# A change to a kernel

A Trainium2 kernel in raw Bass. Each change is traced through the code before it is run; then its result is given, and at the end why.

## The inputs

The reference program's inputs, by name, type and shape:

~~~text
x: float32 [2, 2048, 512]
ctx_1024: float32 [2, 77, 512]
L0_attn_W_in: float32 [1552, 512]
L0_attn_conv_w: float32 [1536, 4]
L0_attn_conv_b: float32 [1536]
L0_attn_A_param: float32 [16]
L0_attn_dt_bias: float32 [16]
L0_attn_W_out: float32 [512, 512]
L0_xattn_q_w: float32 [512, 512]
L0_xattn_q_b: float32 [512]
L0_xattn_k_w: float32 [512, 512]
L0_xattn_k_b: float32 [512]
L0_xattn_v_w: float32 [512, 512]
L0_xattn_v_b: float32 [512]
L0_xattn_o_w: float32 [512, 512]
L0_xattn_o_b: float32 [512]
L0_ffn_slot_query: float32 [1, 16, 512]
L0_ffn_d_Wq: float32 [512, 512]
L0_ffn_d_Wk: float32 [512, 512]
L0_ffn_d_Wv: float32 [512, 512]
L0_ffn_d_Wo: float32 [512, 512]
L0_ffn_d_bq: float32 [512]
L0_ffn_d_bk: float32 [512]
L0_ffn_d_bv: float32 [512]
L0_ffn_d_bo: float32 [512]
L0_ffn_c_Wq: float32 [512, 512]
L0_ffn_c_Wk: float32 [512, 512]
L0_ffn_c_Wv: float32 [512, 512]
L0_ffn_c_Wo: float32 [512, 512]
L0_ffn_c_bq: float32 [512]
L0_ffn_c_bk: float32 [512]
L0_ffn_c_bv: float32 [512]
L0_ffn_c_bo: float32 [512]
L0_ffn_e_ln_g: float32 [16, 512]
L0_ffn_e_ln_b: float32 [16, 512]
L0_ffn_e_W1: float32 [16, 512, 2048]
L0_ffn_e_b1: float32 [16, 2048]
L0_ffn_e_Wg: float32 [16, 512, 2048]
L0_ffn_e_bg: float32 [16, 2048]
L0_ffn_e_W2: float32 [16, 2048, 512]
L0_ffn_e_b2: float32 [16, 512]
~~~

## The kernel

This version passes the check below. Parts that the changes do not touch are left out, as marked.

~~~python
from contextlib import ExitStack
import concourse.bass as bass
import concourse.mybir as mybir
F32 = mybir.dt.float32
ALU = mybir.AluOpType
ACT = mybir.ActivationFunctionType
AX = mybir.AxisListType
P = 128
BATCH, SEQ, D = 2, 2048, 512
TOKENS = BATCH * SEQ
TILES = TOKENS // P
CHUNKS = SEQ // P
KC = D // P
# ... lines 14 to 32 left out
FQ = F // 4
# ... lines 34 to 48 left out
class Stage:
# ... lines 50 to 72 left out
    def sems(self, *names):
        return {n: self.sem(n) for n in names}
# ... lines 75 to 98 left out
MIXER_SEMS = ("zeros", "halo_zeros", "proj_done", "proj_out", "halo_done", "tap_done", "conv_step", "convCB", "prod_done", "convX_step", "convX",
# ... lines 100 to 105 left out
def project_pair(nc, pe, hold, q, bank):
# ... lines 107 to 110 left out
    for i, m in enumerate(PAIRS[q % NP]):
# ... lines 112 to 115 left out
def take_pair(nc, act, hold, q, bank):
# ... lines 117 to 127 left out
    for i in range(2):
        last = nc.scalar.activation(conv[:, m0 + i, :], bank[:, i * BT:(i + 1) * BT], ACT.Identity, bias=convb[:, m0 + i:m0 + i + 1], scale=taps[:, m0 + i, HALO:TAPS])
# ... lines 130 to 144 left out
def add_taps(nc, pool, hold, q):
# ... lines 146 to 148 left out
    pool.wait_ge(s["proj_out"], q + 1)
    pool.wait_ge(s["prod_done"], n)
    for k in range(HALO):
        if k:
            pool.wait_ge(s["convX_step"], 2 * (n - 1) + k)
        last = nc.gpsimd.tensor_tensor(conv, conv, product[:, k, :, :], ALU.add)
        last.then_inc(s["convX_step"] if k < HALO - 1 else s["convX"], 1)
def convolve(nc, dve, hold, q):
    s, b, taps = hold["mix"], q // NP, hold["taps"]
    m0, n = PAIRS[q % NP][0], cb_pairs(q)
    proj, conv = hold["proj"][b % 2], hold["conv"][b % 2]
    dve.wait_ge(s["proj_out"], q + 1)
    dve.wait_ge(s["halo_done"], halo_steps(q))
    if b == 0:
        dve.wait_ge(s["halo_zeros"], 1)
    for k in range(HALO):
        if k:
            dve.wait_ge(s["conv_step"], 2 * (n - 1) + k)
        for i in range(2):
            last = nc.vector.scalar_tensor_tensor(conv[:, m0 + i, :], proj[:, m0 + i, k:k + BT], taps[:, m0 + i, k:k + 1],
                                                  conv[:, m0 + i, :], ALU.mult, ALU.add)
        last.then_inc(s["conv_step"] if k < HALO - 1 else s["convCB"], 1)
def tables_stage(nc, io, hold):
    with Stage(nc, "tab", hold["arena"], PROJ0_AT) as st:
        wdt = st.sb("wdt", [P, KC, HD])
        xblk = [st.sb(f"xblk{i}", [P, SEQ]) for i in range(3)]
        bias = st.sb("bias", [P, 1])
        apar = st.sb("apar", [P, 1])
        zabs = st.sb("zabs", [P, BATCH, 512])
        zrelu = st.sb("zrelu", [P, BATCH, 512])
        zexp = zln = zabs
        arow = zrelu
        atok = st.sb("atok", [P, BATCH, CHUNKS, HEADS])
        carry = st.sb("carry", [P, BATCH, CHUNKS, HEADS])
        carry2 = st.sb("carry2", [P, BATCH, CHUNKS, HEADS])
        cum = st.sb("cum", [P, BATCH, CHUNKS, HEADS])
        neg = st.sb("neg", [P, BATCH, CHUNKS, HEADS])
        pos = st.sb("pos", [P, BATCH, CHUNKS, HEADS])
        cume = st.sb("cume", [P, BATCH, CHUNKS, HEADS])
        norm = st.sb("norm", [P, CHUNKS, HEADS])
        rnorm = st.sb("rnorm", [P, CHUNKS, HEADS])
        tri = st.sb("tri", [P, P])
        ones = st.sb("ones", [P, P])
        wk = shaped(hold["z"][:].rearrange("p b m d -> p (b m d)"), [P, KC, D])
        rate = st.sb("rate", [P, BATCH, CHUNKS, HEADS])
        rateT = st.sb("rateT", [P, 2 * BATCH, P])
        wv = st.sb("wv", [P, KC, D])
        wq, wkT = hold["q_w"], hold["o_w"]
        spare = Place(hold["space"], hold["rows_at"], hold["rows_at"] + 2048)
        ctxT = spare.sb([P, KC, BATCH * CTX])
        kb = st.sb("kb", [P, GROUPS])
        qb = st.sb("qb", [P, GROUPS])
        bk = st.sb("bk", [P, GROUPS])
        vb = st.sb("vb", [CTX, D])
        vtok = hold["v"]
        slotT = st.sb("slotT", [P, KC, SLOTS])
        sqbd = spare.sb([P, GROUPS, HG, SLOTS])
# ... lines 206 to 213 stand in the diff
        win_in = [st.sem(f"win_in{i}") for i in range(3)]
        QB = SEQ // 512
        def small_loads(act):
            act.wait_ge(s["zeros"], 3)
            for q in range(QB):
                act.dma_start(bias[HD * q:HD * q + HEADS, :], io["dt_bias"].rearrange("(h o) -> h o", o=1)).then_inc(s["small"], 16)
                act.dma_start(apar[HD * q:HD * q + HEADS, :], io["A_param"].rearrange("(h o) -> h o", o=1)).then_inc(s["small"], 16)
        SMALL_AP = 2 * QB * 16
        with nc.Block() as block:
            @block.sync
            def _(sp):
                def token_rows(i):
                    b, k = i // KC, i % KC
                    if i >= 3:
                        sp.wait_ge(s["blk_used"], i - 2)
                    sp.dma_start(xblk[i % 3][:], io["xT"][k * P:(k + 1) * P, b * SEQ:(b + 1) * SEQ]).then_inc(blk_in[i % 3], 16)
                def weights_in(dst, src, sem):
                    sp.dma_start(dst[:], src.rearrange("(k p) n -> p k n", p=P)).then_inc(sem, 16)
                def projection_weights(i):
                    n = (2, 0, 1)[i] * D
                    sp.dma_start(hold["win"][:, :, n:n + D], io["WinT"][:, n:n + D].rearrange("(k p) n -> p k n", p=P)).then_inc(win_in[i], 16)
                def mixer_tokens(b):
# ... lines 236 to 242 stand in the diff
                sp.dma_start(wdt[:, :, 0:HEADS], io["WinT"][:, CONV:].rearrange("(k p) n -> p k n", p=P)).then_inc(s["wdt_in"], 16)
                token_rows(0)
                token_rows(1)
                sp.dma_start(hold["taps"][:], io["conv_w"]).then_inc(s["taps_in"], 16)
                sp.dma_start(hold["convb"][:], io["conv_b"]).then_inc(s["taps_in"], 16)
                weights_in(wv, io["v_w"], s["vw_in"])
                token_rows(2)
                sp.dma_start(vb[:], broadcast(io["v_b"].rearrange("(o n) -> o n", o=1), [CTX, D])).then_inc(s["vb_in"], 16)
                for i in range(3, 2 * KC):
                    token_rows(i)
                projection_weights(1)
                projection_weights(2)
                sp.dma_start(slotT[:], io["slotT"].rearrange("(k p) n -> p k n", p=P)).then_inc(s["slot_in"], 16)
                for dst, src in ((qb, io["d_bq"]), (bk, io["d_bk"])):
                    sp.dma_start(dst[:], src).then_inc(s["slot_in"], 16)
                weights_in(wq, io["d_Wq"], s["qw_in"])
                weights_in(wkT, io["d_WkT"], s["kT_in"])
                mixer_tokens(1)
                weights_in(hold["wout"], io["WoutT"], hold["mixer_in"])
                sp.wait_ge(s["rates_out"], 1)
                for b in range(BATCH):
                    for i in range(2):
                        sp.dma_start(io["rates"].rearrange("(i c b g) t -> i b c g t", i=2, b=BATCH, g=GROUPS)[i, b], rateT[:, 2 * b + i, :]).then_inc(s["rates_stored"], 16)
                sp.wait_ge(s["rates_stored"], 16 * 2 * BATCH)
                sp.wait_ge(hold["mixer_in"], 16)
            @block.gpsimd
            def _(pool):
                nc.gpsimd.memset(wdt[:], 0.0).then_inc(s["zeros"], 1)
                nc.gpsimd.memset(bias[:], 0.0).then_inc(s["zeros"], 1)
                nc.gpsimd.memset(apar[:], 0.0).then_inc(s["zeros"], 1)
                nc.gpsimd.memset(hold["ident"][:], 0.0).then_inc(s["zeros"], 1)
                nc.gpsimd.memset(tri[:], 1.0).then_inc(s["zeros"], 1)
                nc.gpsimd.memset(ones[:], 1.0).then_inc(s["zeros"], 1)
                nc.gpsimd.memset(hold["mask"][:], 0.0).then_inc(s["zeros"], 1)
                pool.wait_ge(s["zeros"], 7)
                nc.gpsimd.affine_select(out=hold["ident"][:], in_=hold["ident"][:], compare_op=ALU.not_equal, fill=1.0, base=0,
                                        pattern=[[-1, P]], channel_multiplier=1).then_inc(s["consts"], 1)
                nc.gpsimd.affine_select(out=tri[:], in_=tri[:], compare_op=ALU.is_ge, fill=0.0, base=0,
                                        pattern=[[1, P]], channel_multiplier=-1).then_inc(s["consts"], 1)
                nc.gpsimd.affine_select(out=hold["mask"][:], in_=hold["mask"][:], compare_op=ALU.is_ge, fill=NEG, base=0,
                                        pattern=[[-1, CTX]], channel_multiplier=1).then_inc(s["consts"], 1)
                nc.gpsimd.memset(sqbd[:], 0.0).then_inc(s["zeros"], 1)
                nc.gpsimd.memset(hold["proj"][0][:, :, 0:HALO], 0.0).then_inc(hold["mix"]["halo_zeros"], 1)
                pool.wait_ge(s["consts"], 2)
                nc.gpsimd.tensor_copy(hold["tri"][:], tri[:]).then_inc(s["consts"], 1)
                for q in range(NX):
                    add_taps(nc, pool, hold, q)
            @block.tensor
            def _(pe):
                def step_sizes(i):
                    b, k = i // KC, i % KC
                    pe.wait_ge(blk_in[i % 3], 16 * (i // 3 + 1))
                    for q in range(QB):
# ... lines 296 to 303 stand in the diff
                            last = nc.tensor.matmul(bank[2 + g // 2][:, (g % 2) * 256:(g % 2) * 256 + BATCH * CTX], wk[:, k, g * P:(g + 1) * P],
                                                    ctxT[:, k, :], start=(k == 0), stop=(k == KC - 1))
                    last.then_inc(s["k_ready"], 1)
                def values(b):
                    pe.wait_ge(s["vw_in"], 16)
                    for k in range(KC):
                        last = nc.tensor.matmul(bank[4 + b][0:CTX, :], ctxT[:, k, b * CTX:(b + 1) * CTX], wv[:, k, :],
                                                start=(k == 0), stop=(k == KC - 1))
                    last.then_inc(s["v_ready"], 1)
# ... lines 313 to 325 stand in the diff
                step_sizes(0)
                step_sizes(1)
                values(0)
# ... lines 329 to 340 stand in the diff
                project(3)
                pe.wait_ge(s["exp_ready"], 1)
                pe.wait_ge(s["cum_ready"], 1)
# ... lines 344 to 350 stand in the diff
                    for k in range(KC):
# ... lines 352 to 357 stand in the diff
                    for i in range(2):
                        last = nc.tensor.transpose(RATES[:, (2 * b + i) * P:(2 * b + i + 1) * P], rate[:, b, i * 8:(i + 1) * 8, :], hold["ident"][:])
                last.then_inc(s["rates_turned"], 1)
                pe.wait_ge(s["kT_in"], 16)
                pe.wait_ge(s["sq_ready"], 1)
                pe.wait_ge(s["norm_steps"], 1)
                for k in range(KC):
                    for g in range(GROUPS):
                        last = nc.tensor.matmul(M1[k][:, g * HG * SLOTS:(g + 1) * HG * SLOTS], wkT[:, g, k * P:(k + 1) * P],
                                                sqbd[:, g, :, :], start=True, stop=True)
                    last.then_inc(s["m1_ready"], 1)
                pe.wait_ge(s["rates_out"], 1)
                for g in range(GROUPS):
                    half = (g % 2) * HG * SLOTS
                    last = nc.tensor.matmul(KBIAS[half:half + HG * SLOTS, g // 2:g // 2 + 1], sqbd[:, g, :, :], bk[:, g:g + 1],
                                            start=True, stop=True)
                last.then_inc(s["kbias_ready"], 1)
            @block.scalar
            def _(act):
                small_loads(act)
                act.wait_ge(s["small"], SMALL_AP)
                def take(q):
                    take_pair(nc, act, hold, q, PROJ[q % 2])
                    if q < NX:
                        weigh_taps(nc, act, hold, q)
                act.wait_ge(s["taps_in"], 2 * 16)
                take(0)
# ... lines 385 to 396 stand in the diff
                nc.scalar.activation(pos[:], cum[:], ACT.Exp).then_inc(s["exp_ready"], 1)
                act.wait_ge(s["exp_ready"], 1)
                nc.scalar.activation(hold["decay"][:], neg[:, 0, :, :], ACT.Copy).then_inc(s["tables_ready"], 1)
                for q in range(3, NP):
                    take(q)
                act.wait_ge(s["rates_turned"], 1)
                nc.scalar.activation(rateT[:].rearrange("p i t -> p (i t)"), RATES[:], ACT.Copy).then_inc(s["rates_out"], 1)
                for k in range(KC):
                    act.wait_ge(s["m1_ready"], k + 1)
                    nc.scalar.activation(hold["m1"][:, k, :], M1[k][:, 0:SROWS], ACT.Copy).then_inc(s["m1_done"], 1)
            def running_sums(dve, sums, carry, out, first, before):
                step = first
                for c in range(1, CHUNKS):
                    dve.wait_ge(s["carry_steps"], step)
                    nc.vector.tensor_tensor(carry[:, :, c, :], carry[:, :, c - 1, :],
                                            before.rearrange("p (b c h) -> p b c h", b=BATCH, c=CHUNKS)[:, :, c - 1, :],
                                            ALU.add).then_inc(s["carry_steps"], 1)
                    step += 1
                dve.wait_ge(s["carry_steps"], step)
                return nc.vector.tensor_tensor(out[:], sums.rearrange("p (b c h) -> p b c h", b=BATCH, c=CHUNKS), carry[:], ALU.add)
            @block.vector
            def _(dve):
# ... lines 419 to 424 stand in the diff
                    last = nc.vector.tensor_tensor(hold["k"][:, :, gs, :].rearrange("p b g s -> p g b s"),
                                                   bank[2 + i][:].rearrange("p (g r) -> p g r", g=2)[:, :, 0:BATCH * CTX].rearrange("p g (b s) -> p g b s", b=BATCH),
                                                   broadcast(kb[:, gs].unsqueeze(2).unsqueeze(3), [P, 2, BATCH, CTX]), ALU.add)
                last.then_inc(s["kbd_done"], 1)
                dve.wait_ge(s["vb_in"], 16)
                for b in range(BATCH):
# ... lines 431 to 442 stand in the diff
                running_sums(dve, bank[0][:], carry, cum, 1, bank[1][:]).then_inc(s["cum_ready"], 1)
                convolve(nc, dve, hold, NX)
                dve.wait_ge(s["sums2"], 1)
                running_sums(dve, bank[0][:], carry2, cume, CHUNKS, bank[1][:]).then_inc(s["norm_steps"], 1)
                def by_head(x):
                    return x.rearrange("p c (g h) -> p c g h", g=GROUPS)
                dve.wait_ge(s["exp_ready"], 2)
                dve.wait_ge(s["norm_steps"], 1)
                nc.vector.tensor_tensor(norm[:], pos[:, 1, :, :], cume[:, 1, :, :], ALU.mult).then_inc(s["norm_steps"], 1)
                nc.vector.reciprocal(rate[:, 0, :, :].rearrange("p c (h g) -> p c g h", g=GROUPS), by_head(cume[:, 0, :, :])).then_inc(s["tables_done"], 1)
                dve.wait_ge(s["norm_steps"], 2)
                nc.vector.reciprocal(rnorm[:], norm[:]).then_inc(s["norm_steps"], 1)
                dve.wait_ge(s["norm_steps"], 3)
                nc.vector.tensor_tensor(rate[:, 1, :, :].rearrange("p c (h g) -> p c g h", g=GROUPS), by_head(pos[:, 0, :, :]),
                                        by_head(rnorm[:]), ALU.mult).then_inc(s["tables_done"], 1)
                dve.wait_ge(s["q_ready"], 1)
                for h in range(HG):
                    r = slice(h * HD, (h + 1) * HD)
                    last = nc.vector.tensor_tensor(sqbd[r, :, h, :], bank[2][r, 0:GROUPS * SLOTS].rearrange("p (g q) -> p g q", g=GROUPS),
                                                   broadcast(qb[r, :].unsqueeze(2), [HD, GROUPS, SLOTS]), ALU.add)
                last.then_inc(s["sq_ready"], 1)
                for q in range(NX + 1, NP):
                    convolve(nc, dve, hold, q)
                dve.wait_ge(s["kbias_ready"], 1)
                nc.vector.tensor_scalar(hold["kbias"][:], KBIAS[:, 0:SM], SCALE, None, ALU.mult).then_inc(s["tables_done"], 1)
LN_STEPS = 14
MAGIC = 0x5F3759DF
def norm_factors(nc, dve, sem, first, x, stats):
    n = len(x)
    var, y, t = stats[:, 0:n, 8:9], stats[:, 0:n, 9:10], stats[:, 0:n, 10:11]
    INT = mybir.dt.int32
    for i in range(n):
        last = nc.vector.bn_stats(stats[:, i, 0:6], x[i])
    last.then_inc(sem, 1)
    dve.wait_ge(sem, first + 1)
    nc.vector.memset(var, EPS)
    for i in range(n):
        last = nc.vector.bn_aggr(stats[:, i, 6:8], stats[:, i, 0:6])
    last.then_inc(sem, 1)
    dve.wait_ge(sem, first + 2)
    nc.vector.tensor_tensor(var, var, stats[:, 0:n, 7:8], ALU.add).then_inc(sem, 1)
    dve.wait_ge(sem, first + 3)
    nc.vector.tensor_scalar(y.bitcast(INT), var.bitcast(INT), 1, None, ALU.logical_shift_right).then_inc(sem, 1)
    dve.wait_ge(sem, first + 4)
    nc.vector.tensor_scalar(y.bitcast(INT), y.bitcast(INT), -1.0, float(MAGIC), ALU.mult, ALU.add).then_inc(sem, 1)
    for i in range(3):
        dve.wait_ge(sem, first + 5 + 3 * i)
        nc.vector.tensor_tensor(t, y, y, ALU.mult).then_inc(sem, 1)
        dve.wait_ge(sem, first + 6 + 3 * i)
        nc.vector.scalar_tensor_tensor(t, t, -0.5, var, ALU.mult, ALU.mult).then_inc(sem, 1)
        dve.wait_ge(sem, first + 7 + 3 * i)
        last = nc.vector.scalar_tensor_tensor(y, t, 1.5, y, ALU.add, ALU.mult)
        last.then_inc(sem, 1)
    dve.wait_ge(sem, first + LN_STEPS)
COLUMN_STEPS = 11
def norm_column(nc, dve, sem, first, x, stats):
    var, y, t, half = stats[:, 0, 8:9], stats[:, 0, 9:10], stats[:, 0, 10:11], stats[:, 0, 12:13]
# ... lines 500 to 505 left out
    nc.vector.tensor_scalar(var, var, stats[:, 0, 7:8], None, ALU.add)
    nc.vector.tensor_scalar(half, stats[:, 0, 7:8], EPS, -0.5, ALU.add, ALU.mult).then_inc(sem, 1)
# ... lines 508 to 510 left out
    nc.vector.tensor_scalar(y.bitcast(INT), y.bitcast(INT), -1.0, float(MAGIC), ALU.mult, ALU.add).then_inc(sem, 1)
    for i in range(3):
        dve.wait_ge(sem, first + 5 + 2 * i)
        nc.vector.tensor_scalar(t, y, y, half, ALU.mult, ALU.mult).then_inc(sem, 1)
        dve.wait_ge(sem, first + 6 + 2 * i)
        nc.vector.tensor_scalar(y, t, 1.5, y, ALU.add, ALU.mult).then_inc(sem, 1)
    dve.wait_ge(sem, first + COLUMN_STEPS)
    return nc.vector.tensor_scalar(stats[:, 0, 11:12], stats[:, 0, 6:7], y, -1.0, ALU.mult, ALU.mult)
def layernorm(nc, dve, sem, first, x, stats, out):
    norm_factors(nc, dve, sem, first, x, stats)
    for i in range(len(x)):
        last = nc.vector.tensor_scalar(out[i], x[i], stats[:, i, 6:7], stats[:, i, 9:10], ALU.subtract, ALU.mult)
    return last
def mixer_parts(nc, io, hold, st):
# ... lines 525 to 535 left out
    bank, SC = hold["banks"], hold["score_banks"]
# ... lines 537 to 560 left out
    def project(pe, q):
        if q <= LAST_PAIR:
            project_pair(nc, pe, hold, q, PROJ[q % 2])
    def turn(pe, c):
# ... lines 565 to 568 left out
        if c < LAST:
            for g in range(GROUPS):
                last = nc.tensor.transpose(BTURN[:, g * P:(g + 1) * P], conv[:, 4 + g, at:at + P], hold["ident"][:])
# ... lines 572 to 574 left out
        for g in range(GROUPS):
            last = nc.tensor.transpose(XTURN[:, g * P:(g + 1) * P], conv[:, 8 + g, at:at + P], hold["ident"][:])
# ... lines 577 to 614 left out
    def take(act, q):
        if q <= LAST_PAIR:
            take_pair(nc, act, hold, q, PROJ[q % 2])
            if q % NP < NX:
                weigh_taps(nc, act, hold, q)
    def normalise(act, c):
# ... lines 621 to 623 left out
        for b in range(BATCH):
            last = nc.scalar.activation(x1[u][:, b, :], xr[u][:, b, :], ACT.Identity, bias=stats[u][:, b, 11:12], scale=stats[u][:, b, 9:10])
        last.then_inc(s["x1_done"], 1)
    def weigh_x(dve, c):
        dve.wait_ge(s["x_turned"], c + 1)
        wait_later(dve, s["y_done"], c)
        nc.vector.tensor_tensor(xs[:].rearrange("p (h d) -> p h d", h=HEADS), XTURN[:].rearrange("p (h d) -> p h d", h=HEADS),
                                broadcast(hold["decay"][:, c, :].unsqueeze(2), [P, HEADS, HD]), ALU.mult).then_inc(s["xs_done"], 1)
    def mask_scores(dve, c):
        dve.wait_ge(s["scores_done"], c + 1)
        for h in range(HG):
            nc.vector.tensor_tensor(scores[:, h, :, :], SCORE[h].rearrange("p (g l) -> p g l", g=GROUPS),
                                    broadcast(hold["tri"][:].unsqueeze(1), [P, GROUPS, P]), ALU.mult).then_inc(s["scores_masked"], 1)
    def advance_state(dve, c):
        dve.wait_ge(s["y_done"], c + 1)
        dve.wait_ge(s["state_done"], c + 1)
        for h in range(HG):
            r = slice(h * HD, (h + 1) * HD)
            last = nc.vector.tensor_tensor(state[r, :, r], STATE[r, :].rearrange("p (g q) -> p g q", g=GROUPS)[:, :, r], state[r, :, r], ALU.add)
        last.then_inc(s["state_added"], 1)
    def rate_outputs(dve, c):
# ... lines 645 to 647 left out
        for b in range(BATCH):
            nc.vector.tensor_tensor(yT[:, b, :], Y[:], rateT[c % 2][:, b * GROUPS:(b + 1) * GROUPS, :].rearrange("p g t -> p (g t)"), ALU.mult).then_inc(s["yT_done"], 1)
    def residual(dve, c):
# ... lines 651 to 653 left out
        for b in range(BATCH):
            dve.wait_ge(s["out_done"], 2 * c + b + 1)
            nc.vector.tensor_tensor(xr[u][:, b, :], outputs(c)[b], x_in[u][:, b, :], ALU.add).then_inc(s["res_done"], 1)
    def norm(dve, c):
# ... lines 658 to 661 left out
        nc.vector.scalar_tensor_tensor(stats[u][:, :, 11:12], stats[u][:, :, 6:7], -1.0, stats[u][:, :, 9:10], ALU.mult, ALU.mult).then_inc(s["stats_done"], 1)
    return dict(load_turned=load_turned, load_rates=load_rates, load_residual=load_residual, store=store, project=project, turn=turn, score=score,
                add_to_state=add_to_state, weigh_steps=weigh_steps, project_out=project_out, take_b=take_b, take=take, normalise=normalise,
# ... lines 665 to 689 left out
def cross_rows(nc, io, hold, ring, ring_in, st, first, slots):
# ... lines 691 to 719 left out
    s = st.sems("ob_in", "zeros", "mix_turned", "x1T_done", "q_done", "qT_done", "sc_done", "masked", "top_done", "shifted", "exp_done",
# ... lines 721 to 735 left out
    def turn_x1(pe, t, u, half):
# ... lines 737 to 741 left out
        for k in range(KC):
            last = nc.tensor.transpose(TOK[:, k * P:(k + 1) * P], x1[u][:, k * P:(k + 1) * P], hold["ident"][:])
# ... lines 744 to 763 left out
    def turn_probs(pe, t):
        pe.wait_ge(s["normed"], t + 1)
        for g in range(GROUPS):
            for h in range(HG):
                last = nc.tensor.transpose(SC[0:CTX, g, h * P:(h + 1) * P], pr[:, h * GROUPS + g, :], hold["ident"][:])
# ... lines 769 to 794 left out
    def turn_x2(pe, t, u):
# ... lines 796 to 799 left out
        for k in range(KC):
            last = nc.tensor.transpose(out[:, k * P:(k + 1) * P], x2[u][:, k * P:(k + 1) * P], hold["ident"][:])
# ... lines 802 to 810 left out
    def turn_slots(pe, t):
        pe.wait_ge(s["slot_exp"], t + 1)
        wait_later(pe, s["sp_prT_done"], t)
        for m in range(SM):
            last = nc.tensor.transpose(slot_bank(t)[:, SROWS + m * P:SROWS + (m + 1) * P], sp_pr[:, m, :], hold["ident"][:])
        last.then_inc(s["slot_turned"], 1)
    def weigh_tokens(pe, t, u):
        pe.wait_ge(s["sp_prT_done"], t + 1)
        for m, to in enumerate((TOK, TO)):
# ... lines 820 to 838 left out
    def slot_exponents(act, t):
# ... lines 840 to 845 left out
        for m in range(SM):
            last = nc.scalar.activation(sp_pr[:, m, :], slot_bank(t)[:, m * P:(m + 1) * P], ACT.Exp, bias=shift[:, m:m + 1], scale=SCALE,
# ... lines 848 to 854 left out
    def scale_rows(act, t, u, half):
# ... lines 856 to 858 left out
        nc.scalar.activation(x2[u][:], xr[:], ACT.Identity, bias=stats[:, 0, 11:12], scale=stats[:, 0, 9:10]).then_inc(s["x2_done"], 1)
# ... lines 860 to 867 left out
    def take_scores(dve, t, causal):
# ... lines 869 to 871 left out
        if causal:
            nc.vector.tensor_tensor(probs, src, broadcast(hold["mask"][:].unsqueeze(1).unsqueeze(2), [P, HG, GROUPS, CTX]), ALU.add).then_inc(s["masked"], 1)
# ... lines 874 to 879 left out
    def take_queries(dve, t):
        dve.wait_ge(s["q_done"], t + 1)
        wait_later(dve, s["sc_done"], t)
        nc.vector.tensor_tensor(qT[:], AV[:].rearrange("p (g t) -> p g t", g=GROUPS), broadcast(qbias[:].unsqueeze(2), [P, GROUPS, P]),
                                ALU.add).then_inc(s["qT_done"], 1)
    def slot_maxima(dve, t, b):
# ... lines 886 to 891 left out
        nc.vector.scalar_tensor_tensor(tile_top[:], tile_top[:], SCALE, hold["kbias"][:], ALU.mult, ALU.add).then_inc(s["slot_step"], 1)
# ... lines 893 to 899 left out
    def denominators(dve, t):
        dve.wait_ge(s["exp_done"], t + 1)
        nc.vector.tensor_reduce(den[:], pr[:], AX.X, ALU.add).then_inc(s["den_done"], 1)
# ... lines 903 to 905 left out
    def slot_sums(dve, t, b):
        st_sum = hold["sum"][:, b, :]
        dve.wait_ge(s["slot_exp"], t + 1)
        nc.vector.tensor_tensor(st_sum, st_sum, alpha_of(t)[:], ALU.mult).then_inc(s["slot_sum"], 1)
        dve.wait_ge(s["slot_sum"], 2 * t + 1)
        nc.vector.tensor_tensor(st_sum, st_sum, tile_sum[:], ALU.add).then_inc(s["slot_sum"], 1)
    def add_token(dve, t, b, m):
        z = hold["z"][:, b, m, :]
        dve.wait_ge(s["z_done"], 2 * t + m + 1)
        nc.vector.scalar_tensor_tensor(z, z, alpha_of(t)[:, m:m + 1], (TOK, TO)[m][:], ALU.mult, ALU.add).then_inc(s["z_added"], 1)
    def add_tokens(dve, t, b):
        if isinstance(t, int) and t == 0:
            dve.wait_ge(s["zeros"], 1)
        for m in range(SM):
            add_token(dve, t, b, m)
    def residual(dve, t, u):
# ... lines 922 to 924 left out
        nc.vector.tensor_tensor(xr[:], TO[:], x1b[u][:], ALU.add).then_inc(s["res_done"], 1)
# ... lines 926 to 928 left out
    def add_bias(pool, t, u, half):
        pool.wait_ge(x1_in[u], 16 * (half + 1))
        wait_later(pool, s["res_done"], t - 1)
        nc.gpsimd.tensor_tensor(x1b[u][:], x1[u][:], ob[:], ALU.add).then_inc(s["x1b_done"], 1)
    def normalise(pool, t):
        pool.wait_ge(s["rden_done"], t + 1)
        nc.gpsimd.tensor_tensor(pr[:], pr[:], broadcast(rden[:].unsqueeze(2), [P, HEADS, CTX]), ALU.mult).then_inc(s["normed"], 1)
# ... lines 936 to 954 left out
    with nc.Block() as block:
# ... lines 956 to 1001 left out
        def _(pe):
            pe.wait_ge(mix["zeros"], 1)
            first["project"](pe, NP)
            for c in range(END):
# ... lines 1006 to 1008 left out
                first["project"](pe, q)
                first["add_to_state"](pe, c)
                first["weigh_steps"](pe, c)
                first["project"](pe, q + 1)
                first["project_out"](pe, c)
                first["project"](pe, q + 2)
# ... lines 1015 to 1048 left out
            slots["keep_busy"](pe, 8)
# ... lines 1050 to 1053 left out
            slots["keep_busy"](pe, 6)
            turn_slots(pe, LAST)
            weigh_tokens(pe, LAST, 1)
            slots["keep_busy"](pe, 10)
# ... lines 1058 to 1060 left out
        def _(act):
            first["take"](act, NP)
            for c in range(END):
                q = 3 * c + NP + 1
                first["take_b"](act, c)
                first["take"](act, q)
                if c == END - 2:
                    first["take"](act, q + 1)
                if c:
                    first["normalise"](act, c - 1)
                if c != END - 2:
                    first["take"](act, q + 1)
                first["take"](act, q + 2)
# ... lines 1074 to 1112 left out
        def _(dve):
            nc.vector.memset(hold["top"][:], NEG)
            nc.vector.memset(hold["sum"][:], 0.0)
            dve.wait_ge(mix["zeros"], 1)
# ... lines 1117 to 1183 left out
        def _(pool):
            nc.gpsimd.memset(first["state"][:], 0.0).then_inc(mix["zeros"], 1)
# ... lines 1186 to 1191 left out
            def step(t, u, half, seq):
# ... lines 1193 to 1195 left out
                if isinstance(t, int) and t == 0:
                    pool.wait_ge(mix["res_done"], BATCH * CHUNKS)
                    nc.gpsimd.memset(hold["z"][:], 0.0).then_inc(s["zeros"], 1)
# ... lines 1199 to 1206 left out
def expert_parts(nc, io, hold, ring, ring_in, st):
# ... lines 1208 to 1226 left out
    bias = [d.sb([P, 2, FQ]) for i in range(2)]
# ... lines 1228 to 1242 left out
    y4, k4, v4 = bias[0][:, 0, :], up, gate
# ... lines 1244 to 1247 left out
    bank = [hold["score_banks"][:, i, :] for i in range(4)] + [AV, SLOT, TOK, TO]
    slot_w_in = hold["slot_w_in"]
    s = st.sems("dbv_in", "rows_in", "comb_w_in", "zeros", "consts", "rsum_done", "zn_done", "zn_turned", "znT_done", "ao_done", "aoT_done",
# ... lines 1251 to 1274 left out
    def expert(pe, e, u, half):
        pe.wait_ge(s["hm_done"], e + 1)
        wait_later(pe, s["silu_done"], 2 * e)
        for w in range(2):
# ... lines 1279 to 1289 left out
            for q in range(4):
                last = nc.tensor.matmul(bank[w][q * ROWS:(q + 1) * ROWS, :], pm[u][:, q, :], bias[u][:, w, :], start=False, stop=True)
# ... lines 1292 to 1294 left out
        for i in range(4):
            last = nc.tensor.transpose(bank[2][:, i * P:(i + 1) * P], gu[:].rearrange("r (p i) -> r i p", i=4)[:, i, :], hold["ident"][:])
# ... lines 1297 to 1309 left out
    def masked(dve, e, u):
        wait_later(dve, s["up_done"], 2 * e - 2)
        nc.vector.tensor_tensor(hm[u][:], hT[:], broadcast(pick[:, bass.ds(e, 1), :], [P, KC, ROWS]), ALU.mult)
        nc.vector.tensor_tensor(pm[u][:], quarter[:], broadcast(pick[:, bass.ds(e, 1), :], [P, 4, ROWS]), ALU.mult).then_inc(s["hm_done"], 1)
    def combine_up(dve, e):
        dve.wait_ge(s["silu_done"], 2 * e + 2)
        wait_later(dve, s["gu_turned"], e)
        nc.vector.tensor_tensor(gu[:], up[:], gate[:], ALU.mult).then_inc(s["gu_done"], 1)
# ... lines 1318 to 1367 left out
    def constants(pool):
        nc.gpsimd.memset(pick[:], 0.0).then_inc(s["zeros"], 1)
        nc.gpsimd.memset(fold[:], 0.0).then_inc(s["zeros"], 1)
        nc.gpsimd.memset(even[:], 0.0).then_inc(s["zeros"], 1)
        nc.gpsimd.memset(quarter[:], 0.0).then_inc(s["zeros"], 1)
        pool.wait_ge(s["zeros"], 4)
        nc.gpsimd.affine_select(out=quarter[:], in_=quarter[:], compare_op=ALU.not_equal, fill=1.0, base=0,
                                pattern=[[-1, 4], [0, ROWS]], channel_multiplier=1).then_inc(s["consts"], 1)
        p4 = pick[:].rearrange("p e (b r) -> p e b r", b=BATCH)
        nc.gpsimd.affine_select(out=p4, in_=p4, compare_op=ALU.not_equal, fill=1.0, base=0,
                                pattern=[[1, EXPERTS], [0, BATCH], [-1, SLOTS]], channel_multiplier=0).then_inc(s["consts"], 1)
        for q in range(4):
            if q:
                pool.wait_ge(s["consts"], 2 * q + 2)
            nc.gpsimd.affine_select(out=fold[:], in_=fold[:], compare_op=ALU.not_equal, fill=1.0, base=-q * ROWS,
                                    pattern=[[-1, ROWS]], channel_multiplier=1).then_inc(s["consts"], 1)
            nc.gpsimd.affine_select(out=even[:], in_=even[:], compare_op=ALU.not_equal, fill=0.25, base=-q * ROWS,
                                    pattern=[[0, 4], [-1, ROWS]], channel_multiplier=1).then_inc(s["consts"], 1)
    def biases(pool):
        for i in range(2):
            nc.gpsimd.memset(bias[i][:], 0.0).then_inc(s["zeros"], 1)
        pool.wait_ge(s["zeros"], 6)
        def step(e, u, half):
            wait_later(pool, s["up_done"], 2 * e - 2)
            for w, src in ((0, io["e_b1"]), (1, io["e_bg"])):
                pool.dma_start(bias[u][0:4, w, :], src.rearrange("e (q f) -> e q f", q=4)[bass.ds(e, 1), :, :].rearrange("o q f -> (o q) f")).then_inc(bias_in[u], 16)
# ... lines 1394 to 1397 left out
        nc.gpsimd.memset(kbd[:], 0.0).then_inc(s["zeros"], 1)
        nc.gpsimd.memset(vbd[:], 0.0).then_inc(s["zeros"], 1)
    def keep_busy(pe, n):
        for i in range(n):
            nc.tensor.matmul(bank[2][:, 0:P], hold["ident"][:], hold["ident"][:], start=True, stop=True)
    def turn_tokens(pe, b):
        for m in range(SM):
            i = b * SM + m
            pe.wait_ge(s["zn_done"], i + 1)
            for k in range(KC):
                last = nc.tensor.transpose(bank[i][:, k * P:(k + 1) * P], hold["z"][:, b, m, k * P:(k + 1) * P], hold["ident"][:])
            last.then_inc(s["zn_turned"], 1)
    def multiply(pe):
# ... lines 1411 to 1417 left out
        keep_busy(pe, 6)
# ... lines 1419 to 1424 left out
        for i in range(2):
            keep_busy(pe, 4)
            pe.wait_ge(s["ln_step"], (2, 4)[i])
            if i == 0:
                pe.wait_ge(s["consts"], 10)
            nc.tensor.matmul(bank[7][:, i:i + 1], even[:].rearrange("p q r -> p (q r)"), stats[:, (6, 9)[i]:(7, 10)[i]], start=True, stop=True).then_inc(s["averaged"], 1)
        keep_busy(pe, 12)
        pe.wait_ge(s["h_done"], 1)
        nc.tensor.transpose(bank[6][:, 0:KC * ROWS], h, hold["ident"][:]).then_inc(s["h_turned"], 1)
        experts(pe, lambda e, u, half: expert(pe, e, u, half))
        nc.tensor.matmul(bank[5][:, 0:KC * ROWS], o[:], hold["ident"][:], start=True, stop=False, skip_group_check=True)
# ... lines 1436 to 1491 left out
    def divide_tokens(dve, b, m):
        z = hold["z"][:, b, m, :]
        nc.vector.tensor_scalar(z, z, rsum[:, b, m:m + 1], None, ALU.mult).then_inc(s["zn_done"], 1)
    def normalise(dve):
# ... lines 1496 to 1498 left out
        nc.vector.tensor_tensor(slot, slot, dbo, ALU.add).then_inc(s["o_step"], 1)
        dve.wait_ge(s["dbv_in"], 16)
        dve.wait_ge(s["ao_done"], 1)
        for hh in range(HG):
            r = slice(hh * HD, (hh + 1) * HD)
            src = bank[4][r, :].rearrange("p (gb h q) -> p gb h q", h=HG, q=SLOTS)[:, :, hh, :].rearrange("p (g b) q -> p g b q", g=GROUPS)
            last = nc.vector.tensor_tensor(aoT[r, :, :, :], src,
                                           broadcast(dbv[r, :].unsqueeze(2).unsqueeze(3), [HD, GROUPS, BATCH, SLOTS]), ALU.add)
        last.then_inc(s["aoT_done"], 1)
        dve.wait_ge(s["consts"], 10)
        nc.vector.tensor_tensor(pm[0][:], quarter[:], broadcast(pick[:, 0:1, :], [P, 4, ROWS]), ALU.mult)
        dve.wait_ge(s["o_step"], 1)
        dve.wait_ge(s["wo_done"], 1)
        nc.vector.tensor_tensor(o[:], bank[5][:, 0:P], slot, ALU.add).then_inc(s["ln_step"], 1)
# ... lines 1513 to 1520 left out
        nc.vector.scalar_tensor_tensor(spread, off, off, var, ALU.mult, ALU.add).then_inc(s["ln_step"], 1)
        dve.wait_ge(s["o_step"], 3)
        nc.vector.scalar_tensor_tensor(centred, o[:], middle, ln_g, ALU.subtract, ALU.mult).then_inc(s["o_step"], 1)
        dve.wait_ge(s["averaged"], 2)
        nc.vector.tensor_scalar(half, bank[7][:, 1:2], EPS, -0.5, ALU.add, ALU.mult)
        nc.vector.tensor_scalar(t, bank[7][:, 1:2], EPS, None, ALU.add).then_inc(s["ln_step"], 1)
# ... lines 1527 to 1529 left out
        nc.vector.tensor_scalar(y.bitcast(INT), y.bitcast(INT), -1.0, float(MAGIC), ALU.mult, ALU.add).then_inc(s["ln_step"], 1)
        for i in range(3):
            dve.wait_ge(s["ln_step"], 7 + 2 * i)
            nc.vector.tensor_scalar(t, y, y, half, ALU.mult, ALU.mult).then_inc(s["ln_step"], 1)
            dve.wait_ge(s["ln_step"], 8 + 2 * i)
            nc.vector.tensor_scalar(y, t, 1.5, y, ALU.add, ALU.mult).then_inc(s["ln_step"], 1)
        dve.wait_ge(s["ln_step"], 13)
        dve.wait_ge(s["o_step"], 4)
        nc.vector.scalar_tensor_tensor(h, centred, y, ln_b, ALU.mult, ALU.add).then_inc(s["h_done"], 1)
        nc.vector.tensor_tensor(o[:], o[:], b2, ALU.add)
        dve.wait_ge(s["h_turned"], 1)
        turned = bank[6][:, 0:KC * ROWS]
        nc.vector.tensor_tensor(hm[0][:], turned.rearrange("p (k r) -> p k r", k=KC), broadcast(pick[:, 0:1, :], [P, KC, ROWS]), ALU.mult).then_inc(s["hm_done"], 1)
# ... lines 1543 to 1557 left out
        dve.wait_ge(s["zeros"], 8)
        for src, dst, bias_, ready, done in ((bank[4], kbd, cbk, s["k_done"], s["kbd_done"]), (bank[5], vbd, cbv, s["v_done"], s["vbd_done"])):
            dve.wait_ge(ready, 1)
            for hh in range(HG):
                r = slice(hh * HD, (hh + 1) * HD)
                last = nc.vector.tensor_tensor(dst[r, :, :, hh, :], src[r, 0:GROUPS * ROWS].rearrange("p (g b q) -> p g b q", g=GROUPS, b=BATCH),
                                               broadcast(bias_[r, :].unsqueeze(2).unsqueeze(3), [HD, GROUPS, BATCH, SLOTS]), ALU.add)
            last.then_inc(done, 1)
        for i in range(BATCH * SM):
            dve.wait_ge(s["vo_done"], i + 1)
            nc.vector.scalar_tensor_tensor(hold["vo"][:, i // SM, i % SM, :], cbo[:], 1.0 / HEADS, bank[VO_BANKS[i]][:],
                                           ALU.mult, ALU.add).then_inc(s["vo_out"], 1)
    return dict(fetch_extra=fetch_extra, fetch_rows=fetch_rows, stream=stream, constants=constants, biases=biases, turn_tokens=turn_tokens,
                multiply=multiply, take_tokens=take_tokens, activate=activate_all, invert_sums=invert_sums, divide_tokens=divide_tokens,
                normalise=normalise, keep_busy=keep_busy)
# ... lines 1573 to 1578 left out
def combine_stage(nc, io, hold):
    with Stage(nc, "cmb") as st:
# ... lines 1581 to 1593 left out
        bank = st.banks()
        s = st.sems("sc_done", "sc_out", "top_done", "shifted", "exp_done", "den_done", "rden_done", "normed", "pr_turned", "prT_done",
# ... lines 1596 to 1616 left out
        def turn(pe, i, u):
            pe.wait_ge(s["normed"], i + 1)
            wait_later(pe, s["prT_done"], i - 1)
            for j in range(T2):
                for m in range(SM):
                    at = (j * SM + m) * P
                    last = nc.tensor.transpose(bank[2 + u][:, at:at + P], pr[u][:, j, m * P:(m + 1) * P], hold["ident"][:])
# ... lines 1624 to 1631 left out
        def take_scores(dve, i, u, b):
            dve.wait_ge(s["sc_done"], i + 1)
            wait_later(dve, s["shifted"], i - 1)
            nc.vector.scalar_tensor_tensor(sc[u][:], bank[u][:].rearrange("p (t r) -> p t r", t=T2), SCALE,
                                           broadcast(hold["kb2"][:, b, :, :].rearrange("p g r -> p (g r)").unsqueeze(1), [P, T2, SROWS]),
                                           ALU.mult, ALU.add).then_inc(s["sc_out"], 1)
            dve.wait_ge(s["sc_out"], i + 1)
            nc.vector.tensor_reduce(top[u][:], sc[u][:].rearrange("p t (h q) -> p (t h) q", q=SLOTS), AX.X, ALU.max).then_inc(s["top_done"], 1)
        def denominators(dve, i, u):
            dve.wait_ge(s["exp_done"], i + 1)
            nc.vector.tensor_reduce(den[:], pr[u][:].rearrange("p t (h q) -> p (t h) q", q=SLOTS), AX.X, ALU.add).then_inc(s["den_done"], 1)
# ... lines 1643 to 1645 left out
        def residual(dve, i, u, half):
            dve.wait_ge(x2_in[u], 16 * (half + 1))
            wait_later(dve, s["out_done"], i - 1)
            for j in range(T2):
                dve.wait_ge(s["o_done"], T2 * i + j + 1)
                last = nc.vector.tensor_tensor(xr[u][:, j, :], bank[4 + 2 * u + j][:], x2[u][:, j, :], ALU.add)
# ... lines 1652 to 1654 left out
            nc.vector.scalar_tensor_tensor(stats[u][:, :, 11:12], stats[u][:, :, 6:7], -1.0, stats[u][:, :, 9:10], ALU.mult, ALU.mult).then_inc(s["stats_done"], 1)
# ... lines 1656 to 1662 left out
        def normalise(act, i, u, half):
            act.wait_ge(s["stats_done"], i + 1)
            wait_later(act, stored[u], 16 * half)
            for j in range(T2):
                last = nc.scalar.activation(out[u][:, j, :], xr[u][:, j, :], ACT.Identity, bias=stats[u][:, j, 11:12], scale=stats[u][:, j, 9:10])
# ... lines 1668 to 1673 left out
        def softmax_norm(pool, i, u):
            pool.wait_ge(s["rden_done"], i + 1)
            nc.gpsimd.tensor_tensor(pr[u][:].rearrange("p t (h q) -> p (t h) q", q=SLOTS), pr[u][:].rearrange("p t (h q) -> p (t h) q", q=SLOTS),
                                    broadcast(rden[u][:].unsqueeze(2), [P, T2 * HEADS, SLOTS]), ALU.mult).then_inc(s["normed"], 1)
# ... lines 1678 to 1755 left out
def decoder_layer(nc, io):
    with Stage(nc, "all") as keep:
        ring = keep.sb("ring", [P, UNITS, UNIT])
        ring_in = [nc.alloc_semaphore(f"ring_in{i}") for i in range(UNITS)]
        hold = dict(
            arena=ring[:].rearrange("p u n -> p (u n)"),
            ident=keep.sb("ident", [P, P]),
# ... lines 1763 to 1782 left out
        with Stage(nc, "att") as att:
# ... lines 1784 to 1795 left out
            with Stage(nc, "mxw") as mxw:
# ... lines 1797 to 1809 left out
                hold["mix"] = mxw.sems(*MIXER_SEMS)
# ... lines 1811 to 1813 left out
INPUTS = {"conv_w": "L0_attn_conv_w", "conv_b": "L0_attn_conv_b", "A_param": "L0_attn_A_param", "dt_bias": "L0_attn_dt_bias",
          "q_w": "L0_xattn_q_w", "q_b": "L0_xattn_q_b", "k_w": "L0_xattn_k_w", "k_b": "L0_xattn_k_b", "v_w": "L0_xattn_v_w",
# ... lines 1816 to 1819 left out
def kernel(**inputs):
# ... lines 1821 to 1838 left out
    for name in ("conv_b", "q_b", "k_b", "d_bq", "d_bk", "d_bv", "c_bq", "c_bk", "c_bv"):
        arrays[name] = np.ascontiguousarray(arrays[name].reshape(-1, P).T)
    nc = bacc.Bacc("TRN2", target_bir_lowering=False, num_devices=1)
    io = {name: nc.dram_tensor(f"in_{name}", a.shape, F32, kind="ExternalInput").ap() for name, a in arrays.items()}
# ... lines 1843 to 1850 left out
~~~

## The check

Each version is built for the chip and then run in the instruction-level simulator with its race detector on. The run must end, and the outputs must be finite and agree with the reference within bounds. A version can fail by a data race, a semaphore race, a deadlock, NaN or inf, wrong values, a read of memory that it has not written, or a refusal by the build. The simulator fills memory that was never written with NaN and refuses most reads of bytes that still belong to an earlier tile.

## Change 1, to the kernel above

~~~diff
--- before.py
+++ after.py
@@ -206,8 +206,8 @@
         bank = st.banks()
         PROJ, RATES = bank[6:8], bank[5]
         M1, KBIAS = (bank[0], bank[1], bank[3], bank[4]), bank[5]
-        s = st.sems("consts", "zeros", "small", "wdt_in", "ctx_in", "kw_in", "vw_in", "qw_in", "kT_in", "vb_in", "slot_in", "taps_in", "blk_used",
-                    "dt_ready", "softplus", "dt_steps", "a_ready", "a_turned", "atok_ready", "cum_ready", "exp_ready",
+        s = st.sems("consts", "zeros", "small", "wdt_in", "ctx_in", "kb_in", "kw_in", "vw_in", "qw_in", "kT_in", "vb_in", "slot_in", "taps_in", "blk_used",
+                    "dt_ready", "softplus", "logs", "dt_steps", "a_ready", "a_turned", "atok_ready", "cum_ready", "exp_ready",
                     "sums1", "sums2", "carry_steps", "norm_steps", "tables_ready", "tables_done", "rates_turned", "rates_out", "rates_stored", "k_ready", "v_ready", "vtok_ready",
                     "q_ready", "sq_ready", "m1_ready", "kbias_ready", "kbd_done", "m1_done")
         blk_in = [st.sem(f"blk_in{i}") for i in range(3)]
@@ -236,7 +236,7 @@
                     sp.dma_start(hold["xT"][b][:], io["xT"][:, b * BT:(b + 1) * BT].rearrange("(k p) n -> p k n", p=P)).then_inc(hold["xT_in"][b], 16)
                 weights_in(wk, io["k_w"], s["kw_in"])
                 sp.dma_start(ctxT[:], io["ctxT"].rearrange("(k p) n -> p k n", p=P)).then_inc(s["ctx_in"], 16)
-                sp.dma_start(kb[:], io["k_b"]).then_inc(s["ctx_in"], 16)
+                sp.dma_start(kb[:], io["k_b"]).then_inc(s["kb_in"], 16)
                 projection_weights(0)
                 mixer_tokens(0)
                 sp.wait_ge(s["zeros"], 1)
@@ -296,8 +296,11 @@
                         last = nc.tensor.matmul(bank[b][HD * q:HD * (q + 1), :], wdt[:, k, :], xblk[i % 3][:, q * 512:(q + 1) * 512],
                                                 start=(k == 0), stop=(k == KC - 1))
                     last.then_inc(s["blk_used"], 1)
+                def keep_busy(n):
+                    for i in range(n):
+                        nc.tensor.matmul(bank[6][:, 0:P], hold["ident"][:], hold["ident"][:], start=True, stop=True)
                 def keys():
-                    pe.wait_ge(s["ctx_in"], 2 * 16)
+                    pe.wait_ge(s["ctx_in"], 16)
                     pe.wait_ge(s["kw_in"], 16)
                     for g in range(GROUPS):
                         for k in range(KC):
@@ -313,13 +316,15 @@
                 def turn_steps(b):
                     pe.wait_ge(s["kbd_done"], 1)
                     pe.wait_ge(s["consts"], 2)
-                    pe.wait_ge(s["a_ready"], b + 1)
+                    pe.wait_ge(s["a_ready"], 2 - b)
                     for sub in range(4):
                         last = nc.tensor.transpose(bank[2 + b][:, sub * P:(sub + 1) * P], arow[:, b, sub * P:(sub + 1) * P], hold["ident"][:])
                     last.then_inc(s["a_turned"], 1)
                 def project(q):
                     pe.wait_ge(win_in[q // 2], 16)
                     project_pair(nc, pe, hold, q, PROJ[q % 2])
+                pe.wait_ge(s["consts"], 1)
+                keep_busy(16)
                 keys()
                 project(0)
                 pe.wait_ge(s["wdt_in"], 16)
@@ -329,12 +334,14 @@
                 step_sizes(2)
                 step_sizes(3)
                 values(1)
-                for i in range(KC, 2 * KC):
-                    step_sizes(i)
-                turn_steps(0)
+                step_sizes(4)
                 project(1)
+                step_sizes(5)
+                step_sizes(6)
+                step_sizes(7)
                 project(2)
                 turn_steps(1)
+                turn_steps(0)
                 pe.wait_ge(s["atok_ready"], BATCH)
                 nc.tensor.matmul(bank[0][:], tri[:], atok[:], start=True, stop=True)
                 nc.tensor.matmul(bank[1][:], ones[:], atok[:], start=True, stop=True).then_inc(s["sums1"], 1)
@@ -344,7 +351,6 @@
                 nc.tensor.matmul(bank[0][:], tri[:], neg[:], start=True, stop=True)
                 nc.tensor.matmul(bank[1][:], ones[:], neg[:], start=True, stop=True).then_inc(s["sums2"], 1)
                 project(4)
-                project(5)
                 pe.wait_ge(s["qw_in"], 16)
                 pe.wait_ge(s["slot_in"], 3 * 16)
                 for g in range(GROUPS):
@@ -352,6 +358,7 @@
                         last = nc.tensor.matmul(bank[2][:, g * SLOTS:(g + 1) * SLOTS], wq[:, k, g * P:(g + 1) * P], slotT[:, k, :],
                                                 start=(k == 0), stop=(k == KC - 1))
                 last.then_inc(s["q_ready"], 1)
+                project(5)
                 pe.wait_ge(s["tables_done"], BATCH)
                 pe.wait_ge(s["vtok_ready"], BATCH)
                 for b in range(BATCH):
@@ -385,12 +392,13 @@
                 for b in range(BATCH):
                     act.wait_ge(s["blk_used"], KC * (b + 1))
                     nc.scalar.activation(zabs[:, b, :], bank[b][:], ACT.Abs, bias=bias[:]).then_inc(s["softplus"], 1)
-                    nc.scalar.activation(zrelu[:, b, :], bank[b][:], ACT.Relu, bias=bias[:]).then_inc(s["softplus"], 1)
-                    act.wait_ge(s["softplus"], 4 * b + 2)
+                    act.wait_ge(s["softplus"], 2 * b + 1)
                     nc.scalar.activation(zexp[:, b, :], zabs[:, b, :], ACT.Exp, scale=-1.0).then_inc(s["softplus"], 1)
-                    act.wait_ge(s["softplus"], 4 * b + 3)
-                    nc.scalar.activation(zln[:, b, :], zexp[:, b, :], ACT.Ln, bias=1.0).then_inc(s["softplus"], 1)
-                take(1)
+                    if b == 0:
+                        take(1)
+                for b in (1, 0):
+                    act.wait_ge(s["softplus"], 2 * b + 2)
+                    nc.scalar.activation(zln[:, b, :], zexp[:, b, :], ACT.Ln, bias=1.0).then_inc(s["logs"], 1)
                 take(2)
                 act.wait_ge(s["cum_ready"], 1)
                 nc.scalar.activation(neg[:], cum[:], ACT.Exp, scale=-1.0).then_inc(s["exp_ready"], 1)
@@ -419,6 +427,7 @@
                 nc.vector.memset(carry[:, :, 0, :], 0.0)
                 nc.vector.memset(carry2[:, :, 0, :], 0.0).then_inc(s["carry_steps"], 1)
                 dve.wait_ge(s["small"], SMALL_AP)
+                dve.wait_ge(s["kb_in"], 16)
                 dve.wait_ge(s["k_ready"], 1)
                 for i in range(GROUPS // 2):
                     gs = slice(2 * i, 2 * i + 2)
@@ -431,12 +440,16 @@
                     dve.wait_ge(s["v_ready"], b + 1)
                     nc.vector.tensor_tensor(vtok[:, b, :], bank[4 + b][0:CTX, :], vb[:], ALU.add).then_inc(s["vtok_ready"], 1)
                 for b in range(BATCH):
-                    dve.wait_ge(s["softplus"], 4 * (b + 1))
-                    nc.vector.tensor_tensor(arow[:, b, :], zrelu[:, b, :], zln[:, b, :], ALU.add).then_inc(s["dt_steps"], 1)
-                    dve.wait_ge(s["dt_steps"], b + 1)
-                    nc.vector.tensor_scalar(arow[:, b, :], arow[:, b, :], apar[:], None, ALU.mult).then_inc(s["a_ready"], 1)
-                for b in range(BATCH):
-                    dve.wait_ge(s["a_turned"], b + 1)
+                    dve.wait_ge(s["softplus"], 2 * b + 1)
+                    nc.vector.tensor_scalar(zrelu[:, b, :], bank[b][:], bias[:], 0.0, ALU.add, ALU.max).then_inc(s["dt_steps"], 1)
+                    dve.wait_ge(s["dt_steps"], 2 * b + 1)
+                    nc.vector.tensor_scalar(zrelu[:, b, :], zrelu[:, b, :], apar[:], None, ALU.mult).then_inc(s["dt_steps"], 1)
+                dve.wait_ge(s["dt_steps"], 2 * BATCH)
+                for i, b in enumerate((1, 0)):
+                    dve.wait_ge(s["logs"], i + 1)
+                    nc.vector.scalar_tensor_tensor(arow[:, b, :], zln[:, b, :], apar[:], zrelu[:, b, :], ALU.mult, ALU.add).then_inc(s["a_ready"], 1)
+                for i, b in enumerate((1, 0)):
+                    dve.wait_ge(s["a_turned"], i + 1)
                     nc.vector.tensor_copy(atok[:, b, :, :].rearrange("p (q i) h -> p i q h", q=QB),
                                           bank[2 + b][:].rearrange("p (i q h) -> p i q h", i=4, q=QB)[:, :, :, 0:HEADS]).then_inc(s["atok_ready"], 1)
                 dve.wait_ge(s["sums1"], 1)
~~~

### Trace

1. The hunks, in order.
 - Semaphores: `kb_in` and `logs` are added.
 - SP: the `kb` load moves from `ctx_in` to `kb_in`.
 - PE: `keep_busy` writes bank[6] columns 0..127 from `ident`; `keys` waits `ctx_in` 16.
 - PE: `turn_steps(b)` waits `a_ready` at 2 - b; `consts` 1 and `keep_busy(16)` come before `keys()`.
 - PE order: step_sizes(4), project(1), step_sizes(5..7), project(2), turn_steps(1), turn_steps(0).
 - PE: project(5) moves behind the `wq` matmuls on bank[2].
 - ACT: Relu is dropped, `softplus` is recounted, Ln is split off for b = 1, 0 on `logs`, and take(1) moves between the two b trips.
 - DVE: a `kb_in` wait; `zrelu` is built from bank[b]; `arow` comes from `scalar_tensor_tensor`; the atok copies run for b = 1, 0.

2. `ctx_in` and `kb_in`. `ctx_in` now has one increment, 16 from the `ctxT` load, and `keys()` waits 16, so the full count means that data landed. The removed half of the old wait covered `kb`. Its printed reader is the key-bias add on DVE, and `dve.wait_ge(s["kb_in"], 16)` stands ahead of it. Both counts match.

3. `keep_busy(16)`. Is `ident` complete at `consts` 1? The first increment belongs to the affine_select on `hold["ident"]`, itself behind `zeros` 7, and Pool's three selects are issued in that order. The existing `consts` 2 wait for the first two constants uses the same counting. The matmul reads SBUF operands and writes 128 fp32 columns of one bank, which is legal.
 Bank[6] is also PROJ[0]. project(0) writes it later from the same engine, and the Trainium skill's TensorE page states that matmuls start and complete in program order. ACT reads bank[6] only in take(0). `project_pair`'s start flags are left out; every keep_busy group is closed with start and stop. Pool needs nothing from PE before `consts` 1, so no cycle starts here.

4. `softplus` by hand. b=0: Abs makes 1, the wait is 1, Exp makes 2. b=1: Abs makes 3, the wait is 3, Exp makes 4. Only ACT increments it. Ln for b=1 waits 4, then for b=0 waits 2, so each in-place read of `zabs` follows its Exp. `logs` becomes 1 for b=1, 2 for b=0.

5. DVE's new PSUM read. Does reading bank[b] collide with ACT or PE? DVE waits 1 for b=0 and 3 for b=1, the completed Abs of that very bank; Exp then reads `zabs`, not PSUM. Abs waited for `blk_used` 4 or 8, so the bank is also finished by PE. While DVE reads bank[0], PE may run step_sizes(4..7) on bank[1] or project on banks 6 and 7: different banks. PE next writes banks 0 and 1 in the `tri` and `ones` matmuls, after `atok_ready` 2, which DVE reaches only after these reads.

6. Operand legality and first writes. `tensor_scalar(zrelu, bank[b], bias, 0.0, ADD, MAX)` has one PSUM tensor, one pointer scalar and one immediate; the kernel mixes the latter two in `tensor_scalar(y, t, 1.5, y, ...)`. `bias` and `apar` are covered by the earlier `small` wait, and the loads followed `zeros` 3, so the memset padding is ordered too.
 `dt_steps`: b=0 makes 1, waits 1, makes 2; b=1 makes 3, waits 3, makes 4; the wait on 4 precedes the combined step. Those waits are needed, since DVE program order does not secure a read after a write.
 The final value is zln*apar + relu*apar, equal to the old (relu + ln)*apar. Output and in1 are the same elements, not shifted ones, and both SBUF tensors start at partition 0.

7. Reversed batches. DVE makes `a_ready` 1 for b=1 after `logs` 1, then 2 for b=0 after `logs` 2. turn_steps(1) waits 2-1 = 1; turn_steps(0) waits 2. PE makes `a_turned` 1 from bank[3], then 2 from bank[2]; DVE waits 1 and copies bank[3], waits 2 and copies bank[2]. While DVE copies bank[3], PE writes bank[2]. The old key data in those banks was released by `kbd_done`. All four pairings agree, including the reversed indices.

8. Can take(1), now ahead of the second Abs, deadlock? It needs project(1), issued after step_sizes(4). That step needs token row 4, for which SP waits `blk_used` 2. project(1) needs `win_in[0]`, loaded before the rows. Neither needs ACT's second trip. PE then does steps 5, 6 and 7; row 7 waits `blk_used` 5, met by step 4. `blk_used` reaches 8, releasing the second Abs.
 The waits inside `take_pair` and `weigh_taps` are partly left out; Pool's printed `add_taps` needs `proj_out` and `prod_done` and nothing from the later softplus chain.

9. project(2) before the turns: `win_in[1]` is loaded right after token row 7, and bank[6] was consumed by take(0). ACT does both Ln steps before take(2), so the PE turn does not wait on an ACT step that itself needs that turn. DVE's convolve(NX) still has take(2) ahead of `cum_ready` on ACT. project(3) reuses bank[7] after take(1), now earlier.

10. project(5) after the queries. Bank[2] was last read by the atok copy, covered by `atok_ready` 2. DVE reads the query result on `q_ready`, then holds it; PE's later work up to `m1_ready` uses banks 7, 5, 0, 1, 3, 4. project(5) needs take(3), which ACT reaches after its exps, themselves behind `cum_ready` only. `tables_done` needs nothing from project(5). ACT's take(5) gets project(5) before its wait on `rates_turned`. No cycle.

11. Does early take(1) overwrite live `xblk` bytes? The placement of `proj`, `conv` and the product is left out. take(0) already writes another pair of the same `proj` and `conv` while `xblk` is live, and the diff moves no address; no printed line shows an overlap.

12. Forecast: no fault follows from the printed lines. The riskiest new access is DVE reading bank[b] beside ACT, closed by `dve.wait_ge(s["softplus"], 2 * b + 1)`; next is the reversed turn order, closed by `2 - b` with `enumerate((1, 0))`. The remaining doubt is the unprinted waits in the take functions. A pass is expected.

Verdict before the run: it passes the check (chance of passing: 88 in 100).

### Result

The version passed the check.

## Why change 1 passed

A near version failed with a data race:

~~~text
PsumBankConflict: PSUM bank conflict (core 0): DVE READ(tab_bank0) and the earlier Activation READ(tab_bank0) both use PSUM bank 0, partitions 0-31, and nothing orders them: the earlier instruction is Activation instruction #18 and engine DVE is only synchronized with Activation instructions through #0.
Prior Instruction I-369 : ACT Activation wait:S[tab_blk_used]>=4 out=[dt.float32@all_ring_set+6274:[[24576, 128], [1, 512]]] in=[dt.float32@tab_bank0_set:[[512, 128], [1, 512]], dt.float32@all_ring_set+6272:[[24576, 128], [1, 1]], 1, 0] func=ActivationFunctionType.Abs  update:S[tab_softplus]++1
[cut]
~~~

From that version to this one:

~~~diff
--- before.py
+++ after.py
@@ -441,5 +441,5 @@
                     nc.vector.tensor_tensor(vtok[:, b, :], bank[4 + b][0:CTX, :], vb[:], ALU.add).then_inc(s["vtok_ready"], 1)
                 for b in range(BATCH):
-                    dve.wait_ge(s["blk_used"], KC * (b + 1))
+                    dve.wait_ge(s["softplus"], 2 * b + 1)
                     nc.vector.tensor_scalar(zrelu[:, b, :], bank[b][:], bias[:], 0.0, ALU.add, ALU.max).then_inc(s["dt_steps"], 1)
                     dve.wait_ge(s["dt_steps"], 2 * b + 1)
~~~

The place that could most easily have broken is the Relu's move from ACT to DVE. Before the change, `ACT.Abs` and `ACT.Relu` both read `bank[b]` on ACT, one in-order engine, so no second engine touched that bank at that point. Now DVE's `tensor_scalar(zrelu[:, b, :], bank[b][:], ...)` reads the bank that ACT's Abs reads.

`dve.wait_ge(s["softplus"], 2 * b + 1)` keeps them apart. The counts are Abs 1 and Exp 2 for b=0, then Abs 3 and Exp 4 for b=1. The waits of 1 and 3 are therefore met by the completed Abs of the same bank, and the Exp that follows reads `zabs` in SBUF.

The near version waited `KC * (b + 1)` on `blk_used`. For b=0 that is 4, the value Abs itself waits for: `wait:S[tab_blk_used]>=4`. PE's increments meet both waits, and neither wait orders the two readers against each other. The message names DVE and ACT reads of `tab_bank0` and says that DVE was synchronized with ACT only through #0, while Abs is #18. It shows b=0; the same fault for b=1 is likely.

The deciding rule is in the message and on the Trainium skill's PSUM page: two engines on one bank and quadrant must be ordered, two reads included. On the chip this pair is not run.

The trace in hindsight. Step 5 decided it: it asked whether DVE's new PSUM read meets ACT's and closed that with the `softplus` counts 1 and 3, which recount correctly.

Step 3 is false in "ACT reads bank[6] only in take(0)": `take(q)` passes `PROJ[q % 2]`, so the printed `take(2)` reads bank[6] too. Its conclusion stands, since keep_busy precedes all of them.

Steps 3, 8 and 11 admitted left-out lines: the start flags of `project_pair`, the waits of the take functions and the buffer placement. Step 9 also needs the unprinted value of `NX`. The pass settles those doubts for the simulator only.

To carry over. When one of two reads of a PSUM bank moves to another engine, check that the new reader waits on the other reader's completion, not merely on the producer's semaphore that releases both.
